# Interleaving the second batch's first context chunk with the second pass over the upper weight tiles (ring item numbering, SP loads, Pool and ACT order)

A Trainium2 kernel in raw Bass, reviewed for correctness before it was run.

## The reference

~~~python
import numpy as np
import jax
import jax.numpy as jnp
def _softmax(x, axis=-1):
    return jax.nn.softmax(x, axis=axis)
def _gelu(x):
    return jax.nn.gelu(x, approximate=True)
def _silu(x):
    return jax.nn.silu(x)
def _sigmoid(x):
    return jax.nn.sigmoid(x)
def _layernorm(x, axis=-1, eps=1e-05):
    m = jnp.mean(x, axis=axis, keepdims=True)
    v = jnp.var(x, axis=axis, keepdims=True)
    return (x - m) / jnp.sqrt(v + eps)
def _scatter_add(tgt, idx, src, axis=0):
    return tgt.at[idx].add(src)
def _segment_sum(src, seg, n):
    return jax.ops.segment_sum(src, seg, n)
kernel_name = 'mk_flamingo_gated_d1_seqx_r2_639a69'
def setup_inputs(seed: int=0):
    np.random.seed(seed)
    _w = jnp.asarray
    def _rec_inputs():
        import jax
        import jax.numpy as jnp
        _rk = jax.random.key(seed)
        x = -0.000125 + 0.9999 * jax.random.normal(jax.random.fold_in(_rk, 1), (2, 1024, 2048), jnp.float32)
        _lenS = 1024 - jax.random.randint(jax.random.fold_in(_rk, 7), (2,), 0, max(1, 1024 // 4) + 1, jnp.int32)
        _lenS2 = 2048 - jax.random.randint(jax.random.fold_in(_rk, 8), (2,), 0, max(1, 2048 // 4) + 1, jnp.int32)
        _ctx_4096P = jax.random.normal(jax.random.fold_in(_rk, 11), (2, 16, 2048), jnp.float32)
        _ctx_4096c = jax.random.dirichlet(jax.random.fold_in(_rk, 511), 0.3 * jnp.ones((16,), jnp.float32), (2, 2048))
        _ctx_4096t = jnp.einsum('bsk,bkd->bsd', _ctx_4096c, _ctx_4096P)
        _ctx_4096t = _ctx_4096t * jax.lax.rsqrt(jnp.mean(jnp.square(_ctx_4096t)) + 1e-12) * 0.953939
        ctx_4096 = -5.72187e-05 + 0.999849 * (_ctx_4096t + 0.3 * jax.random.normal(jax.random.fold_in(_rk, 611), (2, 2048, 2048), jnp.float32))
        _g = jax.random.normal(jax.random.fold_in(_rk, 9001), (2, 1), jnp.float32)
        _g = jnp.sign(_g) * jnp.maximum(jnp.abs(_g), 1.0) + (_g == 0) * 1.0
        g_xattn = _g[0]
        g_ffn = _g[1]
        return (x, ctx_4096, g_xattn, g_ffn)
    x, ctx_4096, g_xattn, g_ffn = _rec_inputs()
    def _L0_xattn_setup():
        import jax, jax.numpy as jnp
        import numpy as np
        QMIN = 0.0
        QMAX = 255.0
        def fake_quant(x, scale, zp):
            s = scale.reshape(())
            z = zp.reshape(())
            q = jnp.clip(jnp.round(x / s + z), QMIN, QMAX)
            return (q - z) * s
        key = jax.random.key(seed)
        k1, k2 = jax.random.split(key)
        B, M, K, N = (4, 1024, 2048, 2048)
        x1 = jax.random.normal(k1, (B, M, K), dtype=jnp.float32)
        x2 = jax.random.normal(k2, (B, K, N), dtype=jnp.float32)
        x1_scale = jnp.full((1,), 8.0 / 255.0, dtype=jnp.float32)
        x1_zp = jnp.full((1,), 128.0, dtype=jnp.float32)
        x2_scale = jnp.full((1,), 8.0 / 255.0, dtype=jnp.float32)
        x2_zp = jnp.full((1,), 128.0, dtype=jnp.float32)
        return {'x1': x1, 'x2': x2, 'x1_scale': x1_scale, 'x1_zp': x1_zp, 'x2_scale': x2_scale, 'x2_zp': x2_zp}
    _L0_xattn_all = _L0_xattn_setup()
    _L0_xattn_in = {k: v for k, v in _L0_xattn_all.items() if k in ('x1_scale', 'x1_zp', 'x2_scale', 'x2_zp')}
    del _L0_xattn_all
    def _L0_ffn_setup():
        import jax, jax.numpy as jnp
        import numpy as np
        EPS = 1e-05
        QN, QP = (-128.0, 127.0)
        key = jax.random.key(seed)
        kx, kw = jax.random.split(key)
        x = jax.random.normal(kx, (4, 1024, 2048), dtype=jnp.float32)
        weight = jax.random.normal(kw, (2048, 2048), dtype=jnp.float32)
        return {'x': x, 'weight': weight}
    _L0_ffn_all = _L0_ffn_setup()
    _L0_ffn_in = {k: v for k, v in _L0_ffn_all.items() if k in ('weight',)}
    del _L0_ffn_all
    return {'x': x, 'ctx_4096': ctx_4096, 'g_xattn': g_xattn, 'g_ffn': g_ffn, 'L0_xattn_x1_scale': _L0_xattn_in['x1_scale'], 'L0_xattn_x1_zp': _L0_xattn_in['x1_zp'], 'L0_xattn_x2_scale': _L0_xattn_in['x2_scale'], 'L0_xattn_x2_zp': _L0_xattn_in['x2_zp'], 'L0_ffn_weight': _L0_ffn_in['weight']}
def reference(x, ctx_4096, g_xattn, g_ffn, L0_xattn_x1_scale, L0_xattn_x1_zp, L0_xattn_x2_scale, L0_xattn_x2_zp, L0_ffn_weight):
    import jax
    import jax.numpy as jnp
    def _L0_xattn_ref(x1, x2, x1_scale, x1_zp, x2_scale, x2_zp):
        import jax, jax.numpy as jnp
        import numpy as np
        QMIN = 0.0
        QMAX = 255.0
        def fake_quant(x, scale, zp):
            s = scale.reshape(())
            z = zp.reshape(())
            q = jnp.clip(jnp.round(x / s + z), QMIN, QMAX)
            return (q - z) * s
        q1 = fake_quant(x1, x1_scale, x1_zp)
        q2 = fake_quant(x2, x2_scale, x2_zp)
        return jnp.matmul(q1, q2)
    def _L0_ffn_ref(x, weight):
        import jax, jax.numpy as jnp
        import numpy as np
        EPS = 1e-05
        QN, QP = (-128.0, 127.0)
        s = QP / jnp.clip(jnp.max(jnp.abs(x), axis=-1, keepdims=True), 1e-05, None)
        q = jnp.clip(jnp.round(x * s), QN, QP)
        xq = q / s
        scale_w = 1.0 / jnp.clip(jnp.mean(jnp.abs(weight)), EPS, None)
        tw = jnp.clip(jnp.round(weight * scale_w), -1.0, 1.0)
        out = jnp.einsum('bsi,oi->bso', xq, tw) / scale_w
        return out
    x = x + jnp.tanh(g_xattn[0]) * _L0_xattn_ref(_layernorm(x, axis=-1), ctx_4096, L0_xattn_x1_scale, L0_xattn_x1_zp, L0_xattn_x2_scale, L0_xattn_x2_zp)
    x = x + jnp.tanh(g_ffn[0]) * _L0_ffn_ref(_layernorm(x, axis=-1), L0_ffn_weight)
    return x
_drawn_inputs = setup_inputs
def setup_inputs(seed=0):
    import zlib
    import numpy as np
    out = dict(_drawn_inputs(seed))
    spreads = {}
    factors = {}
    for name, (base, spread) in spreads.items():
        noise = np.random.default_rng([zlib.crc32(name.encode()), seed]).standard_normal(out[name].shape)
        drawn = base * np.exp(spread * noise) if base else spread * noise
        out[name] = jnp.asarray(drawn.astype(out[name].dtype))
    for name, factor in factors.items():
        out[name] = (out[name] * factor).astype(out[name].dtype)
    return out
~~~

## The kernel before

This version passed the check below.

~~~python
import concourse.bass as bass
from concourse import mybir
from contextlib import ExitStack
def flamingo_gated_block(nc, x, ctx, g_xattn, g_ffn, s1, z1, s2, z2, weight, out):
    f32, bf16 = mybir.dt.float32, mybir.dt.bfloat16
    i8, i16, i32 = mybir.dt.int8, mybir.dt.int16, mybir.dt.int32
    ALU, ACT, AX = mybir.AluOpType, mybir.ActivationFunctionType, mybir.AxisListType
    P = 128
    B, S, D = x.shape
    M = S // P
    K = D // P
    NC = 512
    C = D // NC
    U = C * M
    KP = 2
    PIECES = K // KP
    PW = KP * NC
    NB = 4
    WT = D // P
    TP = 3
    HELD = WT // 2
    TPC = NC // P
    EPS, FLOOR, QP = 1e-5, 1e-5, 127.0
    assert K == WT and M == 2 * NB and K * P == D and ctx.shape == (B, D, D)
    def unit(b, ffn, c, m):
        return (2 * b + ffn) * U + (c // 2) * 2 * M + (m // NB) * 2 * NB + (c % 2) * NB + m % NB
    UPPER = C * PIECES
    AGAIN = UPPER + 2 * HELD
    LATER = AGAIN + 2 * HELD
    def ctx_item(piece):
        return piece if piece < UPPER else LATER + piece - UPPER
    def turn_ln1(b, m):
        return m if b == 0 else 4 * M + m
    def turn_ln2(b, m):
        if b == 1:
            return 5 * M + m
        return M + m if m < 2 else M + TPC + m if m < NB else 2 * M + m
    def turn_w(t):
        return M + 2 + t if t < TPC else M + NB + t if t < HELD else 2 * M + t
    def times(n):
        return sum(1 for i in range(n % TP, n + 1, TP) if not turn_w(HELD) <= i <= turn_w(WT - 1))
    def turned(n):
        return 16 * (n // 2 + 1)
    def again_item(t, half):
        return AGAIN + 2 * (t - HELD) + half
    LN1_OPS, LN2_OPS, PEAK_OPS = 8, 6, 6
    x_t = x.rearrange("b (m p) d -> (b m) p d", p=P)
    out_t = out.rearrange("b (m p) d -> (b m) p d", p=P)
    ctx_t = ctx.rearrange("b (g p i) n -> b g p i n", p=P, i=KP)
    w_t = weight.rearrange("(t p) i -> t p i", p=P)
    es = ExitStack()
    with es:
        def sb(name, shape, dt):
            return es.enter_context(nc.sbuf_tensor(name, shape, dt))
        def sem(name):
            return es.enter_context(nc.semaphore(name))
        h = sb("h", [P, M, D], f32)
        lhs = sb("lhs", [P, M, K, P], bf16)
        q2 = sb("q2", [P, 2, K, NC], bf16)
        tw = sb("tw", [P, C, K, NC], bf16)
        w_held = tw[:, :, :, :].rearrange("p c k n -> p (c k n)").bitcast(f32)
        ring = sb("ring", [P, NB, PW], f32)
        ctx_i8 = sb("ctx_i8", [P, NB, PW], i8)
        tile_i8 = sb("tile_i8", [P, TP, D], i8)
        turned_i8 = sb("turned_i8", [P, 2, D // 2], i16)
        smalls = sb("smalls", [P, 360], f32)
        taken = [0]
        def small(*shape):
            n = shape[0] * (shape[1] if len(shape) > 1 else 1)
            taken[0] += n
            ap = smalls[:, taken[0] - n:taken[0]]
            return ap.rearrange("p (a n) -> p a n", n=shape[1]) if len(shape) > 1 else ap
        raw = small(6)
        th = small(2)
        dz = small(2)
        inv_s = small(2)
        two_inv = small(1)
        gain1 = small(1)
        gate2 = small(1)
        minus_dz = small(2)
        rest = small(2, 2)
        parts = small(3).bitcast(bf16).rearrange("p (i z) -> p i z", z=2)
        odd = small(2)
        odd_sum = small(1)
        odd_zero = small(1).bitcast(i32)
        stats = small(M, 6 * C)
        a1, b1 = small(M), small(M)
        a2, b2 = small(M), small(M)
        half_amax = small(M)
        gain2 = small(M)
        mv, ve, sd, rs, tsd = ([small(2 if i == 0 else 1) for _ in range(2)] for i in range(5))
        hr1 = small(1)
        hr2, nb2 = small(M), small(M)
        amax = small(2)
        inv_amax = small(1)
        w_part = small(2 * HELD + HELD)
        w_sum = small(1)
        w_all = small(1)
        w_mean = small(1)
        w_scale = small(1)
        gate_w = small(1)
        acc = [es.enter_context(nc.psum_tensor(f"acc{i}", [P, NC], f32)) for i in range(NB)]
        spare = es.enter_context(nc.psum_tensor("spare", [P, D], f32))
        gates_in = sem("gates_in")
        quant_in = sem("quant_in")
        x0_in = [sem(f"x0_in{c}") for c in range(C)]
        x_in = [sem(f"x_in{j}") for j in range(NB)]
        ring_in = [sem(f"ring_in{j}") for j in range(NB)]
        held_in = [sem(f"held_in{t}") for t in range(HELD)]
        ring_used = [sem(f"ring_used{j}") for j in range(NB)]
        consts = sem("consts")
        zero_parts = sem("zero_parts")
        tanh_done = sem("tanh_done")
        ctx_ready = sem("ctx_ready")
        ln1 = sem("ln1")
        ln2 = sem("ln2")
        row_done = sem("row_done")
        sqrt1 = sem("sqrt1")
        sqrt2 = sem("sqrt2")
        peak = sem("peak")
        half_ln = sem("half_ln")
        i8_ready = [sem(f"i8_ready{j}") for j in range(TP)]
        turn_done = [sem(f"turn_done{j}") for j in range(2)]
        lhs_x = sem("lhs_x")
        lhs_h = sem("lhs_h")
        tw_ready = sem("tw_ready")
        held_abs = sem("held_abs")
        w_steps = sem("w_steps")
        w_all_done = sem("w_all_done")
        acc_done = sem("acc_done")
        acc_free = sem("acc_free")
        gain2_done = sem("gain2_done")
        stored = [sem(f"stored{j}") for j in range(NB)]
        block = es.enter_context(nc.Block())
        def flat(ap):
            return ap.rearrange("p a n -> p (a n)")
        def converted(n):
            for b in range(B):
                for m in range(M):
                    if n == turn_ln1(b, m):
                        return lhs_x, b * M + m + 1
                    if n == turn_ln2(b, m):
                        return lhs_h, b * M + m + 1
            return tw_ready, next(t for t in range(WT) if n == turn_w(t)) + 1
        def pairs_apart(n):
            return turned_i8[:, n % 2, :].bitcast(i8).rearrange("p (g q i) -> p g i q", q=P, i=2)
        def landed(eng, i):
            eng.wait_ge(ring_in[i % NB], 16 * (i // NB + 1))
        def overwritten(eng, t):
            if t % TPC == 0:
                for n in (turn_w(t // 2), turn_w(t // 2 + 1)):
                    eng.wait_ge(i8_ready[n % TP], times(n))
        def turn(eng, n):
            if n in (turn_ln2(0, 0), turn_ln1(1, 0), turn_ln2(1, 0)):
                eng.wait_ge(turn_done[(n - 1) % 2], turned(n - 1))
            if turn_w(HELD) <= n <= turn_w(WT - 1):
                for half in range(2):
                    i = again_item(HELD + n - turn_w(HELD), half)
                    eng.wait_ge(ring_used[i % NB], i // NB + 1)
            else:
                eng.wait_ge(i8_ready[n % TP], times(n))
            if n >= 2:
                eng.wait_ge(*converted(n - 2))
            eng.dma_start_transpose(turned_i8[:, n % 2, :].rearrange("p (g q) -> p g q", q=P),
                                    tile_i8[:, n % TP, :].bitcast(i16)).then_inc(turn_done[n % 2], 16)
        @block.sync
        def _(sp):
            loads = []
            def pace(landing, value, size):
                behind = 0
                for earlier, reached, its_size in reversed(loads):
                    if behind >= 2:
                        sp.wait_ge(earlier, reached)
                        break
                    behind += its_size
                loads.append((landing, value, size))
            def load_x(b, m):
                pace(x_in[m % NB], 32 * (2 * b + m // NB + (m % NB > 0)), 2)
                if m > NB:
                    sp.wait_ge(x_in[m % NB], 32 * (2 * b + 1))
                for cols in (slice(0, PW), slice(PW, D)):
                    sp.dma_start(h[:, m, cols], x_t[b * M + m][:, cols]).then_inc(x_in[m % NB], 16)
            def load_item(i, src):
                pace(ring_in[i % NB], 16 * (i // NB + 1), 1)
                if i >= NB:
                    sp.wait_ge(ring_used[i % NB], i // NB)
                place = ring[:, i % NB, :]
                sp.dma_start(place if len(src.shape) == 2 else place.rearrange("p (k n) -> p k n", k=KP),
                             src).then_inc(ring_in[i % NB], 16)
            def load_ctx(piece):
                b, c, p = piece // (C * PIECES), piece // PIECES % C, piece % PIECES
                load_item(ctx_item(piece), ctx_t[b, p, :, :, c * NC:(c + 1) * NC])
            def load_upper(first, n):
                load_item(first + n, w_t[HELD + n // 2][:, n % 2 * PW:(n % 2 + 1) * PW])
            def load_held(t):
                pace(held_in[t], 32, 2)
                for s in range(0, D, PW):
                    sp.dma_start(w_held[:, t * D + s:t * D + s + PW], w_t[t][:, s:s + PW]).then_inc(held_in[t], 16)
            def store(b, pair, m):
                cols = slice(pair * 2 * NC, (pair + 1) * 2 * NC)
                sp.wait_ge(acc_free, NB + 1 + unit(b, 1, 2 * pair + 1, m))
                sp.dma_start(out_t[b * M + m][:, cols], h[:, m, cols]).then_inc(stored[m % NB], 16)
            for c in range(C):
                sp.dma_start(h[:, 0, c * NC:(c + 1) * NC], x_t[0][:, c * NC:(c + 1) * NC]).then_inc(x0_in[c], 16)
            for n, v in enumerate((g_xattn, g_ffn)):
                sp.dma_start(raw[:, n:n + 1], v.rearrange("(a n) -> a n", a=1).to_broadcast([P, 1])).then_inc(gates_in, 16)
            def load_pieces(first, end):
                for piece in range(first, end):
                    load_ctx(piece)
            load_pieces(0, 2)
            load_x(0, 1)
            load_pieces(2, 5)
            load_x(0, 2)
            load_pieces(5, 8)
            load_x(0, 3)
            load_pieces(8, 12)
            load_x(0, 4)
            load_pieces(12, 16)
            for m in range(NB + 1, M):
                load_x(0, m)
            load_pieces(16, 20)
            for t in range(HELD):
                load_held(t)
            load_pieces(20, 32)
            for n in range(2 * HELD - 1):
                load_upper(UPPER, n)
            turn(sp, turn_ln2(0, 0))
            load_upper(UPPER, 2 * HELD - 1)
            turn(sp, turn_ln2(0, 1))
            for n in range(NB):
                load_upper(AGAIN, n)
            for t in range(TPC):
                turn(sp, turn_w(t))
            for m in range(2, NB):
                turn(sp, turn_ln2(0, m))
            for t in range(TPC, HELD):
                turn(sp, turn_w(t))
            for m in range(NB, M):
                turn(sp, turn_ln2(0, m))
            for t in range(HELD, WT):
                if t + 2 < WT:
                    for half in range(2):
                        load_upper(AGAIN, 2 * (t + 2 - HELD) + half)
                turn(sp, turn_w(t))
                if t % 2:
                    store(0, 0, t // 2 - NB)
            load_pieces(UPPER, UPPER + PIECES)
            def replace(first, end):
                for m in range(first, end + 1):
                    if m < end:
                        store(0, 1, m)
                    if m > first:
                        sp.wait_ge(stored[(m - 1) % NB], 16 * (2 + (m - 1) // NB * 2))
                        load_x(1, m - 1)
            replace(0, NB)
            for m in range(NB, M):
                store(0, 0, m)
            load_pieces(UPPER + PIECES, UPPER + PIECES + NB)
            replace(NB, NB + 2)
            load_pieces(UPPER + PIECES + NB, UPPER + 2 * PIECES)
            replace(NB + 2, M)
            load_pieces(UPPER + 2 * PIECES, UPPER + 4 * PIECES)
            for m in range(M):
                turn(sp, turn_ln2(1, m))
            with sp.Fori(0, 2) as pair:
                with sp.Fori(0, 2) as half:
                    for j in range(NB):
                        sp.wait_ge(acc_free, pair * (2 * M) + half * (2 * NB) + (NB + 1 + unit(1, 1, 1, j)))
                        cols = bass.ds(pair * (2 * NC), 2 * NC)
                        sp.dma_start(out_t[bass.ds(half * NB + (M + j), 1), :, cols].rearrange("o p d -> p (o d)"),
                                     flat(h[:, bass.ds(half * NB + j, 1), cols])).then_inc(stored[j], 16)
            for j in range(NB):
                sp.wait_ge(stored[j], 16 * B * 4)
        @block.gpsimd
        def _(pool):
            def quant(n, tile, scale, offset):
                if n >= TP:
                    pool.wait_ge(turn_done[(n - TP) % 2], turned(n - TP))
                nc.gpsimd.tensor_scalar(tile_i8[:, n % TP, :], tile, scale, offset,
                                        ALU.mult, ALU.add).then_inc(i8_ready[n % TP], 1)
            def quant1(b, m):
                pool.wait_ge(ln1, (b * M + m + 1) * LN1_OPS)
                quant(turn_ln1(b, m), h[:, m, :], a1[:, m:m + 1], b1[:, m:m + 1])
            def quant2(b, m):
                pool.wait_ge(peak, (b * M + m + 1) * PEAK_OPS)
                quant(turn_ln2(b, m), h[:, m, :], a2[:, m:m + 1], b2[:, m:m + 1])
            def ctx_quant(piece):
                i = ctx_item(piece)
                landed(pool, i)
                if piece >= NB:
                    pool.wait_ge(ctx_ready, piece - (NB - 1))
                nc.gpsimd.tensor_scalar(ctx_i8[:, piece % NB, :], ring[:, i % NB, :], inv_s[:, 1:2], dz[:, 1:2],
                                        ALU.mult, ALU.add).then_inc(ring_used[i % NB], 1)
            def held_quant(t):
                quant(turn_w(t), w_held[:, t * D:(t + 1) * D], w_scale[:, 0:1], 0.0)
            def again_quant(t):
                n = turn_w(t)
                pool.wait_ge(turn_done[(n - TP) % 2], turned(n - TP))
                for half in range(2):
                    i = again_item(t, half)
                    landed(pool, i)
                    nc.gpsimd.tensor_scalar(tile_i8[:, n % TP, half * PW:(half + 1) * PW], ring[:, i % NB, :],
                                            w_scale[:, 0:1], 0.0, ALU.mult, ALU.add).then_inc(ring_used[i % NB], 1)
            def step(count, ins):
                count[0] += 1
                ins.then_inc(zero_parts, 1)
                pool.wait_ge(zero_parts, count[0])
            pool.wait_ge(consts, 2)
            G, n = nc.gpsimd, [0]
            step(n, G.tensor_scalar(minus_dz[:, :], dz[:, :], -1.0, 0.0, ALU.mult, ALU.add))
            step(n, G.tensor_copy(parts[:, 0, :], minus_dz[:, :]))
            step(n, G.tensor_tensor(rest[:, 0, :], minus_dz[:, :], parts[:, 0, :], ALU.subtract))
            step(n, G.tensor_copy(parts[:, 1, :], rest[:, 0, :]))
            step(n, G.tensor_tensor(rest[:, 1, :], rest[:, 0, :], parts[:, 1, :], ALU.subtract))
            step(n, G.tensor_copy(parts[:, 2, :], rest[:, 1, :]))
            step(n, G.tensor_tensor(odd[:, :], dz[:, :], dz[:, :], ALU.mult))
            step(n, G.tensor_tensor(odd_sum[:, :], odd[:, 0:1], odd[:, 1:2], ALU.add))
            step(n, G.tensor_scalar(odd_zero[:, :], odd_sum[:, :], 0.0, None, ALU.is_gt))
            for m, pieces in enumerate(((1,), (3,), (5, 7), (8, 9))):
                for piece in pieces:
                    ctx_quant(piece)
                quant1(0, m)
            for piece in range(PIECES + 2, 2 * PIECES):
                ctx_quant(piece)
            for m in range(NB, M):
                quant1(0, m)
            for piece in range(2 * PIECES, 4 * PIECES):
                ctx_quant(piece)
            for m in range(2):
                quant2(0, m)
            pool.wait_ge(w_steps, 1)
            nc.gpsimd.partition_all_reduce(w_all[:, :], w_sum[:, :], P, bass.bass_isa.ReduceOp.add).then_inc(w_all_done, 1)
            pool.wait_ge(w_steps, 3)
            for t in range(1, TPC, 2):
                held_quant(t)
            for m in range(2, NB):
                quant2(0, m)
            for t in range(TPC + 1, HELD, 2):
                held_quant(t)
            for m in range(NB, M):
                quant2(0, m)
            for t in range(HELD + 1, WT, 2):
                again_quant(t)
            for half in range(2):
                for piece in range((4 + half) * PIECES, (5 + half) * PIECES):
                    ctx_quant(piece)
                for m in range(half * NB, (half + 1) * NB):
                    quant1(1, m)
            for piece in range(6 * PIECES, 8 * PIECES):
                ctx_quant(piece)
            for m in range(M):
                quant2(1, m)
        @block.scalar
        def _(act):
            for n, v in enumerate((z1, z2, s1, s2)):
                act.dma_start(raw[:, 2 + n:3 + n], v.rearrange("(a n) -> a n", a=1).to_broadcast([P, 1])).then_inc(quant_in, 16)
            act.wait_ge(gates_in, 2 * 16)
            nc.scalar.activation(th[:, :], raw[:, 0:2], ACT.Tanh).then_inc(tanh_done, 1)
            def ctx_quant(piece):
                i = ctx_item(piece)
                landed(act, i)
                if piece >= NB:
                    act.wait_ge(ctx_ready, piece - (NB - 1))
                nc.scalar.activation(ctx_i8[:, piece % NB, :], ring[:, i % NB, :], ACT.Identity,
                                     bias=dz[:, 1:2], scale=inv_s[:, 1:2]).then_inc(ring_used[i % NB], 1)
            def ctx_bf(piece):
                i, chunk, p = ctx_item(piece), piece // PIECES, piece % PIECES
                act.wait_ge(ring_used[i % NB], i // NB + 1)
                if chunk >= 2:
                    act.wait_ge(acc_done, unit((chunk - 2) // C, 0, (chunk - 2) % C, M - 1) + 1)
                nc.scalar.activation(flat(q2[:, chunk % 2, p * KP:(p + 1) * KP, :]), ctx_i8[:, piece % NB, :],
                                     ACT.Copy).then_inc(ctx_ready, 1)
            def ctx_chunk(chunk):
                for p in range(PIECES):
                    ctx_bf(chunk * PIECES + p)
            def deviation1(b, m):
                act.wait_ge(ln1, (b * M + m) * LN1_OPS + 3)
                nc.scalar.activation(sd[0][:, :], ve[0][:, :], ACT.Sqrt).then_inc(sqrt1, 1)
            def deviation2(b, m):
                act.wait_ge(ln2, (b * M + m) * LN2_OPS + 2)
                nc.scalar.activation(sd[1][:, :], ve[1][:, :], ACT.Sqrt).then_inc(sqrt2, 1)
            def halve(b, m):
                t = b * M + m
                act.wait_ge(ln2, (t + 1) * LN2_OPS)
                if t == 0:
                    act.wait_ge(held_abs, HELD)
                for s in range(2):
                    if t:
                        act.wait_ge(peak, (t - 1) * PEAK_OPS + s + 1)
                    cols = slice(s * PW, (s + 1) * PW)
                    nc.scalar.activation(spare[:, cols], h[:, m, cols], ACT.Identity,
                                         bias=nb2[:, m:m + 1], scale=hr2[:, m:m + 1]).then_inc(half_ln, 1)
            def ln_h_bf(b, m):
                n = turn_ln2(b, m)
                act.wait_ge(turn_done[n % 2], turned(n))
                act.wait_ge(acc_done, unit(b, 0, C - 1, m) + 1)
                nc.scalar.activation(lhs[:, m, :, :].rearrange("p (g i) q -> p g i q", i=2), pairs_apart(n),
                                     ACT.Copy).then_inc(lhs_h, 1)
            def upper_sum(*halves):
                for n in halves:
                    i = UPPER + n
                    landed(act, i)
                    place = ring[:, i % NB, :]
                    nc.scalar.activation(place, place, ACT.Abs, accum_out=w_part[:, n:n + 1]).then_inc(ring_used[i % NB], 1)
            def held_sum(t):
                act.wait_ge(held_in[t], 32)
                if t:
                    act.wait_ge(held_abs, t)
                nc.scalar.activation(spare[:, :], w_held[:, t * D:(t + 1) * D], ACT.Abs,
                                     accum_out=w_part[:, 2 * HELD + t:2 * HELD + t + 1]).then_inc(held_abs, 1)
            def held_quant(t):
                n = turn_w(t)
                act.wait_ge(turn_done[(n - TP) % 2], turned(n - TP))
                act.wait_ge(w_steps, 3)
                nc.scalar.activation(tile_i8[:, n % TP, :], w_held[:, t * D:(t + 1) * D], ACT.Identity,
                                     scale=w_scale[:, 0:1]).then_inc(i8_ready[n % TP], 1)
            def again_quant(t):
                n = turn_w(t)
                act.wait_ge(turn_done[(n - TP) % 2], turned(n - TP))
                for half in range(2):
                    i = again_item(t, half)
                    landed(act, i)
                    nc.scalar.activation(tile_i8[:, n % TP, half * PW:(half + 1) * PW], ring[:, i % NB, :], ACT.Identity,
                                         scale=w_scale[:, 0:1]).then_inc(ring_used[i % NB], 1)
            def weight_bf(t):
                c = t // TPC
                overwritten(act, t)
                n = turn_w(t)
                act.wait_ge(turn_done[n % 2], turned(n))
                nc.scalar.activation(tw[:, c, :, t % TPC * P:(t % TPC + 1) * P].rearrange("p (g i) q -> p g i q", i=2),
                                     pairs_apart(n), ACT.Sign).then_inc(tw_ready, 1)
            act.wait_ge(consts, 2)
            ctx_quant(0)
            deviation1(0, 0)
            ctx_bf(0)
            ctx_bf(1)
            ctx_quant(2)
            turn(act, turn_ln1(0, 0))
            ctx_bf(2)
            deviation1(0, 1)
            ctx_bf(3)
            ctx_quant(4)
            ctx_bf(4)
            turn(act, turn_ln1(0, 1))
            ctx_quant(6)
            deviation1(0, 2)
            ctx_bf(5)
            ctx_bf(6)
            ctx_bf(7)
            turn(act, turn_ln1(0, 2))
            ctx_bf(8)
            deviation1(0, 3)
            ctx_bf(9)
            ctx_bf(10)
            turn(act, turn_ln1(0, 3))
            ctx_bf(11)
            deviation1(0, 4)
            for piece in range(12, 16):
                ctx_bf(piece)
            turn(act, turn_ln1(0, NB))
            deviation1(0, NB + 1)
            for m in range(NB + 2, M):
                deviation1(0, m)
                turn(act, turn_ln1(0, m - 1))
            turn(act, turn_ln1(0, M - 1))
            for t in range(HELD - 2):
                held_sum(t)
            ctx_chunk(2)
            for t in range(HELD - 2, HELD):
                held_sum(t)
            ctx_chunk(3)
            upper_sum(*range(6))
            for m in range(NB):
                deviation2(0, m)
                upper_sum(6 + 3 * m)
                halve(0, m)
                upper_sum(*range(7 + 3 * m, min(9 + 3 * m, 2 * HELD)))
            for m in range(2):
                ln_h_bf(0, m)
                held_quant(2 * m)
            for t in range(TPC):
                weight_bf(t)
            held_quant(TPC)
            ln_h_bf(0, 2)
            for m in range(NB, M):
                deviation2(0, m)
                if m == NB:
                    ln_h_bf(0, 3)
                    held_quant(TPC + 2)
                halve(0, m)
            ln_h_bf(0, NB)
            again_quant(HELD)
            for m in range(NB + 1, M):
                ln_h_bf(0, m)
            for t in range(HELD, WT, 2):
                if t + 2 < WT:
                    again_quant(t + 2)
                weight_bf(t)
                weight_bf(t + 1)
            for half in range(2):
                ctx_chunk(4 + half)
                for j in range(NB):
                    m = half * NB + j
                    deviation1(1, m)
                    turn(act, turn_ln1(1, m))
            ctx_chunk(6)
            ctx_chunk(7)
            for m in range(M):
                deviation2(1, m)
                halve(1, m)
                if m >= 2:
                    ln_h_bf(1, m - 2)
            for m in range(M - 2, M):
                ln_h_bf(1, m)
        @block.tensor
        def _(pe):
            pe.wait_ge(zero_parts, 9)
            other_zero = pe.value_load(odd_zero[0:1, 0:1], min_val=0, max_val=1)
            def zero_point_terms(bank, m, cc):
                with pe.Fori(0, K) as k:
                    mk = lhs[:, bass.ds(m, 1), bass.ds(k, 1), :].rearrange("p a b n -> p (a b n)")
                    ck = q2[:, bass.ds(cc, 1), bass.ds(k, 1), :].rearrange("p a b n -> p (a b n)")
                    ones = [[parts[:, i, z:z + 1] for i in range(3)] for z in range(2)]
                    for i in range(3):
                        nc.tensor.matmul(bank, ones[0][i].to_broadcast([P, P]), ck, start=False, stop=False)
                        nc.tensor.matmul(bank, mk, ones[1][i].to_broadcast([P, NC]), start=False, stop=False)
                        for o in range(3):
                            nc.tensor.matmul(bank, ones[0][i].to_broadcast([P, P]), ones[1][o].to_broadcast([P, NC]),
                                             start=False, stop=False)
            for b in range(B):
                with pe.Fori(0, 2) as pair, pe.Fori(0, 2) as half, pe.Fori(0, 2) as cc:
                    for j in range(NB):
                        m = half * NB + j
                        pe.wait_ge(lhs_x, half * NB + (b * M + j + 1))
                        pe.wait_ge(acc_free, pair * (2 * M) + half * (2 * NB) + cc * NB + (unit(b, 0, 0, j) + 1))
                        for k in range(K):
                            if j == 0 and k % KP == 0:
                                pe.wait_ge(ctx_ready, pair * (2 * PIECES) + cc * PIECES + (b * C * PIECES + k // KP + 1))
                            if k == K - 1:
                                with pe.If(other_zero != 0):
                                    zero_point_terms(acc[j][:, :], m, cc)
                            done = nc.tensor.matmul(acc[j][:, :], flat(lhs[:, bass.ds(m, 1), k, :]), flat(q2[:, bass.ds(cc, 1), k, :]),
                                                    start=(k == 0), stop=(k == K - 1))
                        done.then_inc(acc_done, 1)
                with pe.Fori(0, 2) as pair, pe.Fori(0, 2) as half, pe.Fori(0, 2) as cc:
                    for j in range(NB):
                        m = half * NB + j
                        if b == 0 and j == 0:
                            pe.wait_ge(tw_ready, pair * (2 * TPC) + cc * TPC + TPC)
                        pe.wait_ge(lhs_h, half * NB + (b * M + j + 1))
                        pe.wait_ge(acc_free, pair * (2 * M) + half * (2 * NB) + cc * NB + (unit(b, 1, 0, j) + 1))
                        for k in range(K):
                            done = nc.tensor.matmul(acc[j][:, :], flat(lhs[:, bass.ds(m, 1), k, :]),
                                                    flat(tw[:, bass.ds(pair * 2 + cc, 1), k, :]),
                                                    start=(k == 0), stop=(k == K - 1))
                        done.then_inc(acc_done, 1)
        @block.vector
        def _(dve):
            V = nc.vector
            def step(count, s, ins):
                count[0] += 1
                ins.then_inc(s, 1)
                dve.wait_ge(s, count[0])
            V.memset(gate_w[:, :], 0.0).then_inc(acc_free, NB)
            dve.wait_ge(quant_in, 4 * 16)
            n_const = [0]
            step(n_const, consts, V.tensor_scalar(dz[:, :], raw[:, 2:4], -128.0, None, ALU.add))
            step(n_const, consts, V.reciprocal(inv_s[:, :], raw[:, 4:6]))
            step(n_const, consts, V.tensor_scalar(two_inv[:, :], inv_s[:, 0:1], 2.0, None, ALU.mult))
            def gains():
                dve.wait_ge(tanh_done, 1)
                n = n_const
                step(n, consts, V.tensor_scalar(gain1[:, :], th[:, 0:1], raw[:, 4:5], raw[:, 5:6], ALU.mult, ALU.mult))
                step(n, consts, V.tensor_scalar(gate2[:, :], th[:, 1:2], 2.0 / QP, None, ALU.mult))
            def half_rstd(n, s, i, out, done, count):
                dve.wait_ge(done, count)
                step(n, s, V.reciprocal(rs[i][:, :], sd[i][:, :]))
                step(n, s, V.scalar_tensor_tensor(out=tsd[i][:, :], in0=rs[i][:, :], scalar=ve[i][:, 0:1],
                                                  in1=sd[i][:, :], op0=ALU.mult, op1=ALU.add))
                step(n, s, V.reciprocal(out, tsd[i][:, :]))
            def ln_x_var(b, m):
                if b or m:
                    dve.wait_ge(x_in[m % NB], 32 * (2 * b + m // NB + (1 if m % NB else 0)))
                n = [(b * M + m) * LN1_OPS]
                for c in range(C):
                    if b == m == 0:
                        dve.wait_ge(x0_in[c], 16)
                    last = V.bn_stats(stats[:, m, 6 * c:6 * c + 6], h[:, m, c * NC:(c + 1) * NC])
                step(n, ln1, last)
                step(n, ln1, V.bn_aggr(mv[0][:, :], stats[:, m, :]))
                step(n, ln1, V.tensor_scalar(ve[0][:, :], mv[0][:, 1:2], EPS, None, ALU.add))
            def ln_x_scale(b, m):
                n = [(b * M + m) * LN1_OPS + 3]
                half_rstd(n, ln1, 0, hr1[:, :], sqrt1, b * M + m + 1)
                step(n, ln1, V.tensor_scalar(a1[:, m:m + 1], hr1[:, :], two_inv[:, 0:1], None, ALU.mult))
                step(n, ln1, V.scalar_tensor_tensor(out=b1[:, m:m + 1], in0=mv[0][:, 0:1], scalar=a1[:, m:m + 1], in1=dz[:, 0:1],
                                                    op0=ALU.mult, op1=ALU.subtract, reverse1=True))
            def ln_h_var(b, m):
                n = [(b * M + m) * LN2_OPS]
                dve.wait_ge(row_done, b * M + m + 1)
                step(n, ln2, V.bn_aggr(mv[1][:, :], stats[:, m, :]))
                step(n, ln2, V.tensor_scalar(ve[1][:, :], mv[1][:, 1:2], EPS, None, ALU.add))
            def ln_h_scale(b, m):
                n = [(b * M + m) * LN2_OPS + 2]
                half_rstd(n, ln2, 1, hr2[:, m:m + 1], sqrt2, b * M + m + 1)
                step(n, ln2, V.tensor_scalar(nb2[:, m:m + 1], mv[1][:, 0:1], hr2[:, m:m + 1], -1.0, ALU.mult, ALU.mult))
            def ln_h_max(b, m):
                t = b * M + m
                for s in range(2):
                    dve.wait_ge(half_ln, 2 * t + s + 1)
                    V.tensor_reduce(amax[:, s:s + 1], spare[:, s * PW:(s + 1) * PW], AX.X, ALU.max,
                                    apply_absolute_value=True).then_inc(peak, 1)
            def ln_h_peak(b, m):
                n = [(b * M + m) * PEAK_OPS + 2]
                dve.wait_ge(peak, n[0])
                step(n, peak, V.scalar_tensor_tensor(out=half_amax[:, m:m + 1], in0=amax[:, 0:1], scalar=FLOOR / 2,
                                                     in1=amax[:, 1:2], op0=ALU.max, op1=ALU.max))
                step(n, peak, V.reciprocal(inv_amax[:, :], half_amax[:, m:m + 1]))
                step(n, peak, V.tensor_scalar(a2[:, m:m + 1], hr2[:, m:m + 1], inv_amax[:, 0:1], QP, ALU.mult, ALU.mult))
                step(n, peak, V.tensor_scalar(b2[:, m:m + 1], nb2[:, m:m + 1], inv_amax[:, 0:1], QP, ALU.mult, ALU.mult))
            def ln_x_bf(b, m):
                n = turn_ln1(b, m)
                dve.wait_ge(turn_done[n % 2], turned(n))
                V.tensor_copy(lhs[:, m, :, :].rearrange("p (g i) q -> p g i q", i=2), pairs_apart(n)).then_inc(lhs_x, 1)
            def weight_bf(t):
                c = t // TPC
                overwritten(dve, t)
                n = turn_w(t)
                dve.wait_ge(turn_done[n % 2], turned(n))
                V.tensor_scalar(tw[:, c, :, t % TPC * P:(t % TPC + 1) * P].rearrange("p (g i) q -> p g i q", i=2),
                                pairs_apart(n), 1.0, -1.0, ALU.min, ALU.max).then_inc(tw_ready, 1)
            def add_xattn(b, c, m):
                u = unit(b, 0, c, m)
                hc = h[:, m, c * NC:(c + 1) * NC]
                dve.wait_ge(acc_done, u + 1)
                V.scalar_tensor_tensor(out=hc, in0=acc[m % NB][:, :], scalar=gain1[:, 0:1], in1=hc,
                                       op0=ALU.mult, op1=ALU.add).then_inc(acc_free, 1)
                dve.wait_ge(acc_free, u + NB + 1)
                last = V.bn_stats(stats[:, m, 6 * c:6 * c + 6], hc)
                if c == C - 1:
                    last.then_inc(row_done, 1)
            def add_ffn(b, c, m, u=None):
                if u is None:
                    u, hc, gain = unit(b, 1, c, m), h[:, m, c * NC:(c + 1) * NC], gain2[:, m:m + 1]
                    bank = acc[m % NB]
                    if c == 0:
                        V.tensor_scalar(gain, half_amax[:, m:m + 1], gate_w[:, 0:1], None, ALU.mult).then_inc(gain2_done, 1)
                        dve.wait_ge(gain2_done, b * M + m + 1)
                dve.wait_ge(acc_done, u + 1)
                V.scalar_tensor_tensor(out=hc, in0=bank[:, :], scalar=gain, in1=hc,
                                       op0=ALU.mult, op1=ALU.add).then_inc(acc_free, 1)
            w_n = [0]
            def weight_sum():
                dve.wait_ge(held_abs, HELD)
                for j in range(NB):
                    dve.wait_ge(ring_used[j], AGAIN // NB)
                step(w_n, w_steps, V.tensor_reduce(w_sum[:, :], w_part[:, :], AX.X, ALU.add))
            def weight_scale():
                dve.wait_ge(w_all_done, 1)
                step(w_n, w_steps, V.tensor_scalar(w_mean[:, :], w_all[:, :], 1.0 / (D * D), EPS, ALU.mult, ALU.max))
                step(w_n, w_steps, V.reciprocal(w_scale[:, :], w_mean[:, :]))
                step(w_n, w_steps, V.tensor_scalar(gate_w[:, :], w_mean[:, :], gate2[:, 0:1], None, ALU.mult))
            A, Z = range(NB), range(NB, M)
            def ln_h_step(b, m):
                ln_h_var(b, m)
                if m % NB:
                    ln_h_max(b, m - 1)
                ln_h_scale(b, m)
                if m % NB:
                    ln_h_peak(b, m - 1)
            def ln_h_last(b, m):
                ln_h_max(b, m)
                ln_h_peak(b, m)
            def ln_x(b, m):
                ln_x_var(b, m)
                ln_x_scale(b, m)
            for m in A:
                ln_x(0, m)
                if m == 0:
                    gains()
                else:
                    ln_x_bf(0, m - 1)
            add_xattn(0, 0, 0)
            ln_x(0, 4)
            ln_x_bf(0, NB - 1)
            add_xattn(0, 0, 1)
            add_xattn(0, 0, 2)
            ln_x(0, 5)
            add_xattn(0, 0, 3)
            ln_x(0, 6)
            ln_x_bf(0, 4)
            ln_x_var(0, 7)
            add_xattn(0, 1, 0)
            ln_x_scale(0, 7)
            ln_x_bf(0, 5)
            add_xattn(0, 1, 1)
            ln_x_bf(0, 6)
            add_xattn(0, 1, 2)
            ln_x_bf(0, 7)
            add_xattn(0, 1, 3)
            for c in (0, 1):
                for m in Z:
                    add_xattn(0, c, m)
            for m in A:
                add_xattn(0, 2, m)
            for m in A:
                add_xattn(0, 3, m)
                ln_h_step(0, m)
            weight_sum()
            add_xattn(0, 2, NB)
            weight_scale()
            for m in Z[1:]:
                add_xattn(0, 2, m)
            for m in Z:
                add_xattn(0, 3, m)
                if m == NB:
                    ln_h_last(0, NB - 1)
            ln_h_step(0, NB)
            weight_bf(TPC)
            weight_bf(TPC + 1)
            add_ffn(0, 0, 0)
            ln_h_last(0, NB)
            weight_bf(TPC + 2)
            weight_bf(TPC + 3)
            add_ffn(0, 0, 1)
            ln_h_var(0, NB + 1)
            ln_h_scale(0, NB + 1)
            for m in range(2, NB):
                add_ffn(0, 0, m)
                ln_h_step(0, NB + m)
            add_ffn(0, 1, 0)
            ln_h_last(0, M - 1)
            for m in A[1:]:
                add_ffn(0, 1, m)
            for m in Z:
                add_ffn(0, 0, m)
            for m in Z:
                add_ffn(0, 1, m)
            for c in (2, 3):
                for m in A:
                    add_ffn(0, c, m)
            for m in A[:NB - 1]:
                add_ffn(0, 2, NB + m)
                ln_x(1, m)
            add_ffn(0, 2, M - 1)
            ln_x_bf(1, 0)
            add_ffn(0, 3, NB)
            ln_x(1, NB - 1)
            ln_x_bf(1, 1)
            add_ffn(0, 3, NB + 1)
            add_ffn(0, 3, NB + 2)
            ln_x_bf(1, 2)
            add_ffn(0, 3, NB + 3)
            ln_x_bf(1, 3)
            for m in A[:NB - 1]:
                add_xattn(1, 0, m)
            ln_x_var(1, NB)
            add_xattn(1, 0, NB - 1)
            ln_x_scale(1, NB)
            ln_x_var(1, NB + 1)
            add_xattn(1, 1, 0)
            ln_x_scale(1, NB + 1)
            ln_x_var(1, NB + 2)
            add_xattn(1, 1, 1)
            ln_x_scale(1, NB + 2)
            ln_x_bf(1, NB)
            ln_x_var(1, NB + 3)
            add_xattn(1, 1, 2)
            ln_x_scale(1, NB + 3)
            ln_x_bf(1, NB + 1)
            add_xattn(1, 1, 3)
            ln_x_bf(1, NB + 2)
            add_xattn(1, 0, NB)
            ln_x_bf(1, NB + 3)
            for m in Z[1:]:
                add_xattn(1, 0, m)
            for m in Z:
                add_xattn(1, 1, m)
            for m in A:
                add_xattn(1, 2, m)
            for m in A:
                add_xattn(1, 3, m)
                ln_h_step(1, m)
            add_xattn(1, 2, NB)
            ln_h_last(1, NB - 1)
            for m in Z[1:]:
                add_xattn(1, 2, m)
            for m in Z:
                add_xattn(1, 3, m)
                ln_h_step(1, m)
            add_ffn(1, 0, 0)
            ln_h_last(1, M - 1)
            for m in A[1:]:
                add_ffn(1, 0, m)
            for m in A:
                add_ffn(1, 1, m)
            for c in (0, 1):
                for m in Z:
                    add_ffn(1, c, m)
            for half in (A, Z):
                for c in (2, 3):
                    for m in half:
                        add_ffn(1, c, m)
_INS = ["x", "ctx_4096", "g_xattn", "g_ffn", "L0_xattn_x1_scale", "L0_xattn_x1_zp", "L0_xattn_x2_scale",
        "L0_xattn_x2_zp", "L0_ffn_weight"]
def kernel(**inputs):
    import numpy as np
    import concourse.bacc as bacc
    from concourse.bass_utils import run_bass_kernel_spmd
    nc = bacc.Bacc("TRN2", target_bir_lowering=False, num_devices=1, dynamic_dma_scratch_size=64)
    arrays, args = {}, []
    for name in _INS:
        a = np.ascontiguousarray(inputs[name])
        arrays[f"in_{name}"] = a
        args.append(nc.dram_tensor(f"in_{name}", a.shape, mybir.dt.from_np(a.dtype), kind="ExternalInput").ap())
    shape = np.asarray(inputs["x"]).shape
    out = nc.dram_tensor("out", shape, mybir.dt.float32, kind="ExternalOutput").ap()
    flamingo_gated_block(nc, args[0], args[1], args[2], args[3], args[4], args[5], args[6], args[7], args[8], out)
    return run_bass_kernel_spmd(nc, [arrays], core_ids=[0]).results[0]["out"]
~~~

## The change

The change brings forward the loading and quantising of chunk 4 of the context, the first chunk of batch 1, so that it overlaps the second pass over the upper weight tiles instead of following it. From weight tile `MIXED` onwards each pair of weight halves in the four-slot ring is followed by two context pieces, and `again_item` and `ctx_item` are renumbered to match. Pool quantises those pieces around its own weight tiles, and ACT converts them four at a time after each pair of weight conversions. Batch 1 should then start its cross-attention matmuls sooner.

~~~diff
--- before.py
+++ after.py
@@ -25,11 +25,16 @@
     def unit(b, ffn, c, m):
         return (2 * b + ffn) * U + (c // 2) * 2 * M + (m // NB) * 2 * NB + (c % 2) * NB + m % NB
     UPPER = C * PIECES
     AGAIN = UPPER + 2 * HELD
-    LATER = AGAIN + 2 * HELD
+    MIXED = WT - PIECES // 2
+    def again_item(t, half):
+        return AGAIN + 2 * (t - HELD) + half + (2 * (t - MIXED) if t > MIXED else 0)
     def ctx_item(piece):
-        return piece if piece < UPPER else LATER + piece - UPPER
+        if piece < UPPER:
+            return piece
+        p = piece - UPPER
+        return again_item(MIXED + p // 2, 0) + 2 + p % 2 if p < PIECES else AGAIN + 2 * HELD + p
     def turn_ln1(b, m):
         return m if b == 0 else 4 * M + m
     def turn_ln2(b, m):
         if b == 1:
@@ -40,10 +45,8 @@
     def times(n):
         return sum(1 for i in range(n % TP, n + 1, TP) if not turn_w(HELD) <= i <= turn_w(WT - 1))
     def turned(n):
         return 16 * (n // 2 + 1)
-    def again_item(t, half):
-        return AGAIN + 2 * (t - HELD) + half
     LN1_OPS, LN2_OPS, PEAK_OPS = 8, 6, 6
     x_t = x.rearrange("b (m p) d -> (b m) p d", p=P)
     out_t = out.rearrange("b (m p) d -> (b m) p d", p=P)
     ctx_t = ctx.rearrange("b (g p i) n -> b g p i n", p=P, i=KP)
@@ -189,10 +192,16 @@
                              src).then_inc(ring_in[i % NB], 16)
             def load_ctx(piece):
                 b, c, p = piece // (C * PIECES), piece // PIECES % C, piece % PIECES
                 load_item(ctx_item(piece), ctx_t[b, p, :, :, c * NC:(c + 1) * NC])
-            def load_upper(first, n):
-                load_item(first + n, w_t[HELD + n // 2][:, n % 2 * PW:(n % 2 + 1) * PW])
+            def load_upper(t, half, again):
+                load_item(again_item(t, half) if again else UPPER + 2 * (t - HELD) + half,
+                          w_t[t][:, half * PW:(half + 1) * PW])
+            def load_again(t):
+                for half in range(2):
+                    load_upper(t, half, True)
+                if t >= MIXED:
+                    load_pieces(UPPER + 2 * (t - MIXED), UPPER + 2 * (t - MIXED) + 2)
             def load_held(t):
                 pace(held_in[t], 32, 2)
                 for s in range(0, D, PW):
                     sp.dma_start(w_held[:, t * D + s:t * D + s + PW], w_t[t][:, s:s + PW]).then_inc(held_in[t], 16)
@@ -221,15 +230,16 @@
             load_pieces(16, 20)
             for t in range(HELD):
                 load_held(t)
             load_pieces(20, 32)
-            for n in range(2 * HELD - 1):
-                load_upper(UPPER, n)
-            turn(sp, turn_ln2(0, 0))
-            load_upper(UPPER, 2 * HELD - 1)
+            for t in range(HELD, WT):
+                load_upper(t, 0, False)
+                if t == WT - 1:
+                    turn(sp, turn_ln2(0, 0))
+                load_upper(t, 1, False)
             turn(sp, turn_ln2(0, 1))
-            for n in range(NB):
-                load_upper(AGAIN, n)
+            for t in (HELD, HELD + 1):
+                load_again(t)
             for t in range(TPC):
                 turn(sp, turn_w(t))
             for m in range(2, NB):
                 turn(sp, turn_ln2(0, m))
@@ -238,28 +248,24 @@
             for m in range(NB, M):
                 turn(sp, turn_ln2(0, m))
             for t in range(HELD, WT):
                 if t + 2 < WT:
-                    for half in range(2):
-                        load_upper(AGAIN, 2 * (t + 2 - HELD) + half)
+                    load_again(t + 2)
                 turn(sp, turn_w(t))
                 if t % 2:
                     store(0, 0, t // 2 - NB)
-            load_pieces(UPPER, UPPER + PIECES)
+            load_pieces(UPPER + PIECES, UPPER + 2 * PIECES)
             def replace(first, end):
                 for m in range(first, end + 1):
                     if m < end:
                         store(0, 1, m)
                     if m > first:
-                        sp.wait_ge(stored[(m - 1) % NB], 16 * (2 + (m - 1) // NB * 2))
+                        sp.wait_ge(stored[(m - 1) % NB], 16 * 2 * (1 + (m - 1) // NB))
                         load_x(1, m - 1)
             replace(0, NB)
             for m in range(NB, M):
                 store(0, 0, m)
-            load_pieces(UPPER + PIECES, UPPER + PIECES + NB)
-            replace(NB, NB + 2)
-            load_pieces(UPPER + PIECES + NB, UPPER + 2 * PIECES)
-            replace(NB + 2, M)
+            replace(NB, M)
             load_pieces(UPPER + 2 * PIECES, UPPER + 4 * PIECES)
             for m in range(M):
                 turn(sp, turn_ln2(1, m))
             with sp.Fori(0, 2) as pair:
@@ -339,14 +345,19 @@
                 held_quant(t)
             for m in range(NB, M):
                 quant2(0, m)
             for t in range(HELD + 1, WT, 2):
+                if t > MIXED:
+                    for piece in range(2):
+                        ctx_quant(UPPER + 2 * (t - 1 - MIXED) + piece)
                 again_quant(t)
-            for half in range(2):
-                for piece in range((4 + half) * PIECES, (5 + half) * PIECES):
-                    ctx_quant(piece)
-                for m in range(half * NB, (half + 1) * NB):
-                    quant1(1, m)
+                if t > MIXED:
+                    for piece in range(2):
+                        ctx_quant(UPPER + 2 * (t - MIXED) + piece)
+            for piece in range(5 * PIECES, 6 * PIECES):
+                ctx_quant(piece)
+            for m in range(M):
+                quant1(1, m)
             for piece in range(6 * PIECES, 8 * PIECES):
                 ctx_quant(piece)
             for m in range(M):
                 quant2(1, m)
@@ -496,14 +507,15 @@
                 if t + 2 < WT:
                     again_quant(t + 2)
                 weight_bf(t)
                 weight_bf(t + 1)
-            for half in range(2):
-                ctx_chunk(4 + half)
-                for j in range(NB):
-                    m = half * NB + j
-                    deviation1(1, m)
-                    turn(act, turn_ln1(1, m))
+                if t >= MIXED:
+                    for p in range(NB):
+                        ctx_bf(UPPER + 2 * (t - MIXED) + p)
+            ctx_chunk(5)
+            for m in range(M):
+                deviation1(1, m)
+                turn(act, turn_ln1(1, m))
             ctx_chunk(6)
             ctx_chunk(7)
             for m in range(M):
                 deviation2(1, m)
~~~

## The check

The check is the build for the chip, then a run in the instruction-level simulator with its race detector on. The run must end, and the outputs must be finite and agree with the reference within bounds. The ways it can end:

A. it passes
B. a data race: two accesses to the same memory (SBUF, PSUM or DRAM) that nothing orders, a PSUM bank conflict among them
C. a semaphore race: a wait that different increments can meet, or an increment or clear that is not ordered with a wait and can change what the wait sees
D. deadlock or hang: instructions wait on each other for ever, whether the build finds the cycle, the simulator stops, or the run times out
E. NaN or inf turns up in an output or on the way
F. wrong values: finite, but they differ from the reference by more than the check allows
G. a read of memory that was never written or still holds another tile's data, or an access out of bounds
H. the build refuses the kernel: no space, an operand or instruction that the hardware rules do not allow, or a check of the builder such as low-precision accumulation
I. the chip stops the program with an error

## The review, before the run

Constants: M=8, PIECES=8, NB=4, TP=3, HELD=8, WT=16, UPPER=32, AGAIN=48, MIXED=12.

**Item numbering.** `again_item` gives t=8..12 → 48..57, then t=13 → 60,61, t=14 → 64,65, t=15 → 68,69. `ctx_item` gives pieces 32,33 → 58,59, 34,35 → 62,63, 36,37 → 66,67, 38,39 → 70,71, and piece 40 → 72. There are no gaps or duplicates, and SP issues the items in ascending order. Every item has exactly one consumer that increments `ring_used`. Safe.

**First-pass loads.** Items 32..47 keep their order, and `turn_ln2(0,0)` still comes before the last half. Safe.

**Stores and x reload.** `16 * 2 * (1 + (m - 1) // NB)` equals the old expression: 32 for the first four rows, 64 for the rest. `stored[j]` has received 2 and then 4 stores by those points. Safe.

**q2 reuse.** `ctx_bf` for chunk 4 waits for `acc_done` ≥ unit(0,0,2,7)+1 = 28, so chunk 2 is finished with that buffer. Pieces stay in order, so the PE's `ctx_ready` thresholds keep their meaning. Safe.

**Races.** `ring` slots are guarded by `ring_used`. `ctx_i8` slots are guarded by `ctx_ready >= piece - 3`. `tile_i8` slots are guarded by `turn_done` of n-3. The new order drops none of these waits.

**Progress across SP, Pool and ACT.** This deserves the least trust, because SP issues both ring loads and transposes in one in-order stream. Load of item i waits for item i-4 to be released.

- SP t=10: loads 56..59 need items 52..55, released by ACT `again_quant(10)` and Pool `again_quant(11)`. Turns 23 and 24 are already issued, so this proceeds.
- SP t=11: loads 60..63 need items 56,57 (ACT `again_quant(12)`) and 58,59 (Pool pieces 32,33, `ctx_ready` ≥ 29,30). ACT has converted 32 pieces, so this proceeds.
- SP t=12: loads 64..67 need Pool `again_quant(13)` (turn 26, issued) and pieces 34,35 (`ctx_ready` ≥ 31,32). This proceeds, and turn 28 is issued.
- SP t=13: `load_again(15)` comes before `turn(sp, turn_w(13))`. Items 68,69 need ACT `again_quant(14)`, which needs turn 27, already issued. Item 70 (piece 38) then waits for `ring_used[2]` ≥ 17, which is the release of item 66 (piece 36).

Piece 36 is quantised by Pool, whose `pool.wait_ge(ctx_ready, piece - (NB - 1))` asks for 33. The count stands at 32 until ACT runs `ctx_bf(32)`; only `ctx_bf` increments that semaphore.

On ACT, the t=12 trip runs `again_quant(14)`, `weight_bf(12)`, `weight_bf(13)`, and only then `ctx_bf(32)`. `weight_bf(13)` waits for turn n=29: `turn_done[1]` ≥ `turned(29)` = 240. Turns 1,3,…,27 give 14·16 = 224. Turn 29 is on SP, behind the load of item 70.

The cycle closes:
- SP's load of item 70 waits for Pool `ctx_quant(36)`.
- Pool `ctx_quant(36)` waits for ACT `ctx_bf(32)`.
- ACT `ctx_bf(32)` sits behind `weight_bf(13)`, which waits for turn 29.
- Turn 29 sits behind SP's load of item 70.

No other increment can break it. ACT's own later odd turns (33 onwards) come after this point in its stream, and DVE increments neither `ctx_ready` nor `ring_used`. PE then starves too, since its second tile pair needs `tw_ready` 16. The older order had no `ctx_ready` wait between the weight loads and their turns, so it could not close this loop.

**Shapes, dtypes, numerics.** Operands and arithmetic are unchanged. `load_pieces` is defined before `load_again` is first called. Nothing new for the builder to refuse.

Chances: A 3%, B 1%, C 1%, D 92%, E 0.5%, F 1%, G 0.5%, H 0.5%, I 0.5%.

Forecast: D

## The result

The version deadlocked.

~~~text
DeadlockException: Deadlock detected!
simulate(): machine quiescent with 18 timeline(s) still parked — deadlock:
  core 0 I-1325: parked on SemWait { wait: SyncWait { sync_type: semaphore, id: 141, ant_name: Some("turn_done1"), wait_mode: sem_ge_imm, wait_value: Some(240), wait_reg: None }, receive_overhead_ns: 8 }
  core 0 I-1327: parked on DeviceAcquire { device: Engine { engine: Activation, component: WAIT_STAGE }, role: OTHER, parts: DeviceParts { mask: 65535, mode: 0 } }
  core 0 I-384: parked on SemWait { wait: SyncWait { sync_type: semaphore, id: 124, ant_name: Some("ring_used2"), wait_mode: sem_ge_imm, wait_value: Some(17), wait_reg: None }, receive_overhead_ns: 0 }
  core 0 I-5009: parked on SemWait { wait: SyncWait { sync_type: semaphore, id: 148, ant_name: Some("acc_done"), wait_mode: sem_ge_imm, wait_value: Some(53), wait_reg: None }, receive_overhead_ns: 7 }
  core 0 I-5011: parked on DeviceAcquire { device: Engine { engine: DVE, component: WAIT_STAGE }, role: OTHER, parts: DeviceParts { mask: 65535, mode: 0 } }
  core 0 I-5013: parked on DeviceAcquire { device: Engine { engine: DVE, component: WAIT_STAGE }, role: OTHER, parts: DeviceParts { mask: 65535, mode: 0 } }
  core 0 I-5015: parked on DeviceAcquire { device: Engine { engine: DVE, component: WAIT_STAGE }, role: OTHER, parts: DeviceParts { mask: 65535, mode: 0 } }
  core 0 I-5017: parked on DeviceAcquire { device: Engine { engine: DVE, component: WAIT_STAGE }, role: OTHER, parts: DeviceParts { mask: 65535, mode: 0 } }
  core 0 I-5019: parked on DeviceAcquire { device: Engine { engine: DVE, component: WAIT_STAGE }, role: OTHER, parts: DeviceParts { mask: 65535, mode: 0 } }
  core 0 I-5020: parked on DeviceAcquire { device: Engine { engine: DVE, component: WAIT_STAGE }, role: OTHER, parts: DeviceParts { mask: 65535, mode: 0 } }
  core 0 I-5021: parked on DeviceAcquire { device: Engine { engine: DVE, component: WAIT_STAGE }, role: OTHER, parts: DeviceParts { mask: 65535, mode: 0 } }
  core 0 I-5022: parked on DeviceAcquire { device: Engine { engine: DVE, component: WAIT_STAGE }, role: OTHER, parts: DeviceParts { mask: 65535, mode: 0 } }
  core 0 I-5742: parked on SemWait { wait: SyncWait { sync_type: semaphore, id: 144, ant_name: Some("tw_ready"), wait_mode: sem_ge_reg, wait_value: None, wait_reg: Some("PE_tmp_2377") }, receive_overhead_ns: 12 }
  core 0 I-862: parked on SemWait { wait: SyncWait { sync_type: semaphore, id: 129, ant_name: Some("ctx_ready"), wait_mode: sem_ge_imm, wait_value: Some(33), wait_reg: None }, 
~~~

## The repair

A later version passed the same check. Against the failing version:

~~~diff
--- before.py
+++ after.py
@@ -506,11 +506,11 @@
             for t in range(HELD, WT, 2):
                 if t + 2 < WT:
                     again_quant(t + 2)
-                weight_bf(t)
-                weight_bf(t + 1)
-                if t >= MIXED:
-                    for p in range(NB):
-                        ctx_bf(UPPER + 2 * (t - MIXED) + p)
+                for i in (t, t + 1):
+                    weight_bf(i)
+                    if i >= MIXED:
+                        for p in range(2):
+                            ctx_bf(UPPER + 2 * (i - MIXED) + p)
             ctx_chunk(5)
             for m in range(M):
                 deviation1(1, m)
~~~

## Why

**The fault** is the place of the four `ctx_bf` calls on ACT. In the trip t=12 the changed loop runs `again_quant(t + 2)`, `weight_bf(t)`, `weight_bf(t + 1)`, and only then `ctx_bf(UPPER + 2 * (t - MIXED) + p)` for p = 0..3. SP and Pool need some of those conversions before `weight_bf(13)` can finish.

Code order on each engine, where tile 13 has transpose number `turn_w(13)` = 29:

- SP, trip t=13: `load_again(15)` comes first, with ring items 68, 69, 70 and 71. Then comes `turn(sp, turn_w(13))`.
- Pool, trip t=15: pieces 36 and 37 (ring items 66 and 67) come first, then `again_quant(15)`.
- ACT, trip t=12: `weight_bf(13)` comes first, then `ctx_bf(32)`.

The waits between them:

1. SP's load of item 70 goes into slot 2 and waits for `ring_used[2]` ≥ 70 // 4 = 17. Only the release of item 66 by Pool's `ctx_quant(36)` gives that.
2. Pool's `ctx_quant(36)` waits for `ctx_ready` ≥ 36 − 3 = 33. Pieces 0..31 have given 32; the next increment is ACT's `ctx_bf(32)`.
3. ACT's `ctx_bf(32)` stands behind `weight_bf(13)`, which waits for `turn_done[1]` ≥ `turned(29)` = 240. The odd turns 1 to 27 give 224.
4. Turn 29 stands behind the load of item 70 on SP.

The tool shows these three waits: `turn_done1` at 240, `ring_used2` at 17 and `ctx_ready` at 33. Two other places in the code use the first two values: ACT's `ctx_bf(36)` for `ring_used2` at 17, and Pool's `quant1(1, 0)` for `turn_done1` at 240. Both come later in their engines' streams, so they cannot be the parked ones.

The remaining parks that are printed are consequences. DVE's `acc_done` 53 is `unit(0, 1, 3, 0) + 1`, the wait of `add_ffn(0, 3, 0)`. The matmuls for that chunk need `tw_ready` 16, while by the code only 13 weight conversions have been made.

**The repair** moves two `ctx_bf` calls directly behind each `weight_bf(i)` with i ≥ `MIXED`. `weight_bf(12)` needs turn 28, which SP issues in its trip t=12, before item 70. ACT then runs `ctx_bf(32)` and `ctx_bf(33)`, so `ctx_ready` reaches 34. Pool can quantise pieces 36 and 37, items 66 and 67 are released, SP loads 70 and 71, and turn 29 follows. After `weight_bf(13)`, `ctx_bf` of 34 and 35 raise `ctx_ready` to 36, which covers Pool's waits of 35 and 36 for pieces 38 and 39.

This cures the cycle. No wait is weakened or removed; only ACT's order changes, and the repaired version passed. The repair leaves the new item numbering, the SP and Pool orders, and the rewritten `stored` expression as they were, so none of them needed changing.

**Not settled:** the tool output is cut off, does not print the current semaphore counts, and does not show the value in `PE_tmp_2377`. The counts 224, 32 and 13 come from the code. Moving SP's last context loads behind turn 29 instead might also break the cycle; not run.

## On a chip

The same hang is to be expected on a chip: the cycle consists of the kernel's own semaphore waits in SP, Pool and ACT instruction order, and no timing lets any of them through. This rests on the code and on the Trainium skill's page "Debugging Trainium Hangs", which names an unsatisfiable set of dependencies or semaphore waits as a cause of kernel hangs; no chip run is shown.

## The review in hindsight

The review was right in both letter and cause. The deciding step was to follow SP through trip t=13 and see that item 70 is issued before `turn(sp, turn_w(13))`. It then compared numbers: `ring_used[2]` ≥ 17, `ctx_ready` at 32 against 33, and `turn_done[1]` at 224 against 240. All three thresholds appear in the tool output. It also checked the earlier trips t=10, 11 and 12 and showed that they proceed, which located the first blocked load.

One sentence is loose: "its second tile pair needs `tw_ready` 16". The PE waits for `pair * (2 * TPC) + cc * TPC + TPC`, so the second pair's first chunk needs 12 and only its second chunk needs 16. DVE's park at `acc_done` 53 agrees with that: it waits for the first unit of that second chunk. The conclusion does not depend on the slip.

## What to carry to other kernels

When two kinds of item are interleaved in one ring, follow each engine's stream through the last trips and write down what every slot wait needs released, and where that release stands in its own engine's order. A buffer further down the chain can block the ring: here the four `ctx_i8` slots, freed by `ctx_ready`, held up a ring slot and through it a transpose on the same SP stream. If an engine both consumes those transposes and frees that buffer, its frees must come often enough that no load issued before a transpose depends on work placed after that transpose's consumer.
